# A change to a kernel

A Trainium2 kernel in raw Bass. Each change is traced through the code before it is run; then its result is given, and at the end why.

## The inputs

From the reference program:

~~~python
kernel_name = 'mk_early_fusion_embed_d1_tok_img256_r4_47d7b4'
~~~

The reference program's inputs, by name, type and shape:

~~~text
x: float32 [8, 64, 128, 64]
x_txt: int32 [8, 77]
L0_tok_W: float32 [64, 1152]
L0_txt_leaf_ids: int32 [2048, 8]
L0_txt_op_ids: int32 [2048, 7]
L0_txt_comp_emb: float32 [256, 64]
L0_txt_op_emb: float32 [64, 64]
L0_txt_W_bin: float32 [192, 64]
L0_txt_b_bin: float32 [64]
L0_txt_gamma: float32 [64]
L0_txt_beta: float32 [64]
L0_attn_Lambda_re: float32 [64]
L0_attn_Lambda_im: float32 [64]
L0_attn_P_re: float32 [64]
L0_attn_P_im: float32 [64]
L0_attn_Q_re: float32 [64]
L0_attn_Q_im: float32 [64]
L0_attn_B_re: float32 [64]
L0_attn_B_im: float32 [64]
L0_attn_C_re: float32 [64, 64]
L0_attn_C_im: float32 [64, 64]
L0_attn_step: float32 [1]
L0_attn_D: float32 [1]
L0_attn_W_fc: float32 [64, 64]
L0_attn_b_fc: float32 [64]
L0_attn_ln_g: float32 [64]
L0_attn_ln_b: float32 [64]
L0_ffn_hl_w: float32 [4, 16, 64]
L0_ffn_hl_b: float32 [4, 16]
L0_ffn_wq: float32 [4, 4, 16, 16]
L0_ffn_wk: float32 [4, 16, 16]
L0_ffn_wv: float32 [4, 16, 16]
L0_ffn_gate_w: float32 [4, 4, 64]
L0_ffn_gate_b: float32 [4, 4]
L0_ffn_ln_g: float32 [16]
L0_ffn_ln_b: float32 [16]
L0_ffn_fc1_w: float32 [16, 16]
L0_ffn_fc1_b: float32 [16]
L0_ffn_fc2_w: float32 [16, 16]
L0_ffn_fc2_b: float32 [16]
L0_ffn_fnorm_g: float32 [16]
L0_ffn_fnorm_b: float32 [16]
L0_ffn_fgate_w: float32 [4, 64]
~~~

## The kernel

This version passes the check below. Parts that the changes do not touch are left out, as marked.

~~~python
from contextlib import ExitStack
import numpy as np
import concourse.bass as bass
from concourse import mybir
F32 = mybir.dt.float32
BF16 = mybir.dt.bfloat16
I32 = mybir.dt.int32
ACT = mybir.ActivationFunctionType
ALU = mybir.AluOpType
AX = mybir.AxisListType
RMAX = bass.bass_isa.ReduceOp.max
P = 128
B, C, T, V = 8, 64, 128, 64
D = 64
# ... lines 15 to 20 left out
NA = -(-L // P)
LP = NA * P
# ... lines 23 to 44 left out
class Chain:
    def __init__(self, eng, sem, base=0):
        self.eng, self.sem, self.base, self.n = eng, sem, base, 0
    def done(self, ins):
        ins.then_inc(self.sem, 1)
        self.n += 1
        return self.n
    def wait(self, n=None):
        self.eng.wait_ge(self.sem, self.base + (self.n if n is None else n))
# ... lines 54 to 56 left out
KH = (L + 1) // 2
KC = -(-KH // P)
# ... lines 59 to 68 left out
class Shared:
    def __init__(self, nc, ctx):
        sb = lambda n, s, d=F32: ctx.enter_context(nc.sbuf_tensor(n, s, d))
# ... lines 72 to 91 left out
        self.hraw = sb("w_hraw", [D, NH * NH])
        self.aff = sb("w_aff", [D, 3])
        self.gb = sb("w_gb", [P, HE])
# ... lines 95 to 101 stand in the diff
    TOK = B * TXT
    TT = -(-TOK // P)
    TW = TT * P
    NL = NLEAF + NOP
    PIECES = ((0, 276), (276, 276), (552, 276), (828, L - 828))
    with ExitStack() as ctx:
        sb = lambda n, s, d=F32: ctx.enter_context(nc.sbuf_tensor(n, s, d))
        ps = lambda n, s: ctx.enter_context(nc.psum_tensor(n, s, F32))
        sem = lambda n: ctx.enter_context(nc.semaphore(n))
        ident = w.ident
        h = hh[:].rearrange("p (a b) d -> p a b d", b=B)
# ... lines 113 to 146 left out
        zs = sb("zs", [P, 2 * TW])
        sq1 = sb("sq1", [P, 2 * TW])
        xt = sb("root", [P, TT, D])
        cq = sb("cq", [H1, 2, D])
        cqs = sb("cqs", [H1, 2, D])
        ct = sb("ct", [P, 2, H1])
# ... lines 153 to 155 left out
        tanc = sb("tanc", [P, NC2])
        stepv = sb("stepv", [P, 1])
        dval = sb("dval", [D, 1])
        coef = sb("coef", [P, 4, H1])
# ... lines 160 to 166 stand in the diff
        ust = sb("ust", [P, 4, 16])
        id_d = nc.dram_tensor("id_d", [NL, TW], BF16).ap()
        psy = ps("psy", [P, 2, 512])
        pst = ps("pst", [P, 512])
        ex = ps("ex", [P, 5, 512])
        flat = ex[:].rearrange("p a b -> p (a b)")
        wf = early[:, 0:16 * 2 * C].rearrange("p (d u c) -> p d u c", u=2, c=C)
        kr = early[0:D, 0:KREV]
        tz = shared[:, 0:2 * HC * (LP + D)].rearrange("p (k x) -> p k x", x=LP + D)
        hq = zs[:, 0:16 * D].rearrange("p (n d) -> p n d", d=D)
        k4 = early[:].rearrange("p (c q h) -> p c q h", q=4, h=H1)
        bc = late[:, 0:NL * TW]
        oh0 = late[:, NL * TW:(NL + NLEAF) * TW].rearrange("p (j k) -> p j k", k=TW)
# ... lines 180 to 182 left out
        om, den = (grid[:, i * NC2 * P:(i + 1) * NC2 * P].rearrange("p (c k) -> p c k", k=P) for i in range(2))
# ... lines 184 to 190 left out
        s_w, s_i, s_txt, s_e, s_id = sem("weights_loaded"), sem("ident_loaded"), sem("text_loaded"), sem("edges_loaded"), sem("ids_loaded")
        s_x = [sem("x0_loaded"), sem("x1_loaded"), sem("x2_loaded")]
        s_rows, s_idt, s_bc = sem("id_rows"), sem("ids_spilled"), sem("ids_spread")
        s_c, s_s, s_t, s_tab = sem("c_loaded"), sem("scalars_loaded"), sem("tan_loaded"), sem("tables_loaded")
        g_ready, g_copied = sem("g_ready"), sem("g_copied")
        y_done, y_out, t_done, t_out = sem("y_done"), sem("y_copied"), sem("t_done"), sem("t_copied")
        ye_done, ye_out = sem("ye_done"), sem("ye_copied")
        dve = sem("vector_steps")
        idf_ok, id_turned, idt_ok, oh_ok = sem("ids_ready"), sem("ids_turned"), sem("ids_copied"), sem("onehot_ready")
        comp_ok, tab_t, tab_tc, tab_m, tab_ok = sem("vocabulary_normed"), sem("tab_turned"), sem("tab_turned_copied"), sem("tab_mult"), sem("tab_ready")
        l1_done, l1_out, ss_done, y1_done, op_done, r1_used = (sem(n) for n in ("l1_done", "l1_copied", "squares_summed", "y1_done", "ops_done", "y1_used"))
        l2_ok, l2_t, l2_tc, l3_done = sem("l2_ready"), sem("l2_turned"), sem("l2_copied"), sem("l3_done")
        txt_ok, s_text, pads, pool_ok = sem("text_done"), sem("text_moved"), sem("pads_zero"), sem("pool_steps")
        turned, inv_ok, kdone, kout, ev_ok = sem("c_turned"), sem("inv_ready"), sem("k_done"), sem("k_copied"), sem("spectrum_ready")
        taps, kr_ok, kr_stored = sem("taps_done"), sem("taps_ready"), sem("taps_stored")
        ops_out, u_ok = sem("ops_copied"), sem("rows_normed")
        weights, w_zero = sem("weights"), sem("weights_zeroed")
# ... lines 208 to 210 left out
        with nc.Block() as block:
            @block.sync
            def _(sp):
# ... lines 214 to 269 left out
                for n, q in (("L0_attn_C", "L0_attn_Q"),):
                    for u, part_ in enumerate(("_re", "_im")):
                        for dst, w_ in ((cq, u), (cqs, 1 - u)):
                            sp.dma_start(dst[0:D, w_, :], t[n + part_]).then_inc(s_c, 16)
                            sp.dma_start(dst[D:H1, w_, :], rows(t[q + part_], 1)).then_inc(s_c, 16)
# ... lines 275 to 281 left out
                sp.dma_start(grid[:, 0:NC2 * P], rows(t["c_tanrow"], P)).then_inc(s_t, 16)
# ... lines 283 to 297 left out
                sp.wait_ge(op_done, 2)
                for dst, n in ((cosb, "c_cos"), (sinb, "c_sin")):
                    sp.dma_start(dst[:, 0:KC - 1], t[n][0:(KC - 1) * P].rearrange("(c p) l -> p c l", p=P)).then_inc(s_tab, 16)
                    sp.dma_start(dst[0:KH - (KC - 1) * P, KC - 1], t[n][(KC - 1) * P:KH]).then_inc(s_tab, 16)
# ... lines 302 to 308 left out
                sp.wait_ge(pads, 1)
                sp.wait_ge(txt_ok, 1)
                for b in range(B):
                    k = 0
                    while k < TXT:
                        a, p = divmod(b * TXT + k, P)
                        n = min(TXT - k, P - p)
                        sp.dma_start(h[k:k + n, NA - 1, b, :], xt[p:p + n, a, :]).then_inc(s_text, 16)
                        k += n
                sp.wait_ge(kr_ok, 1)
                sp.dma_start(krev_d, kr).then_inc(kr_stored, 16)
                sp.wait_ge(kr_stored, 16)
                sp.wait_ge(y_done, 2 * B)
                for k in range(2 * HC):
                    o = D * (k % 2)
                    sp.dma_start(tz[o:o + D, k, :], bass.AP(krev_d.tensor, krev_d.offset + k * KREV, [[1, D], [1, LP + D]])).then_inc(s_tz[k], 16)
                sp.wait_ge(s_text, 16 * 12)
                sp.wait_ge(weights, 16 * 82)
            @block.tensor
            def _(pe):
# ... lines 329 to 342 left out
                def half(b, j):
                    pe.wait_ge(s_x[b % 3], 32 * (b // 3) + 32)
                    if b:
                        pe.wait_ge(y_out, 5 * (b - 1) + 2 * (j + 1))
                    for r in range(KB):
                        mm = pe.matmul(psy[:, j, :], g[:, r], x[:, b % 3, 8 * j:8 * j + 8, r * V:(r + 1) * V], start=(r == 0), stop=(r == KB - 1))
                    mm.then_inc(y_done, 1)
                def turn(b):
                    pe.wait_ge(y_out, 5 * b + 5)
                    if b:
                        pe.wait_ge(t_out, b)
                    else:
                        pe.wait_ge(idt_ok, 2)
                    for a in range(8):
                        mm = pe.matmul(pst[:, a * D:(a + 1) * D], y[:, b % 2, 8 * a:8 * a + 8, :], fold[:], start=True, stop=True)
                    mm.then_inc(t_done, 1)
# ... lines 359 to 365 left out
                pe.matmul(ex[0:NOPS, 4, 2 * P + D:3 * P], opt[:], wc[:, 0, :], start=True, stop=False)
                pe.matmul(ex[0:NOPS, 4, 2 * P + D:3 * P], betb[:], w12[:], start=False, stop=True).then_inc(tab_m, 1)
                half(0, 1)
                pe.wait_ge(s_e, 48)
                for r in range(KB):
                    mm = pe.matmul(ex[:, 0, :], g[:, r], xe[:], start=(r == 0), stop=(r == KB - 1))
                mm.then_inc(ye_done, 1)
                turn(0)
                half(1, 0)
                half(1, 1)
                pe.wait_ge(s_c, 16 * 8)
                pe.transpose(ex[:, 1, 0:H1], cq[:], ident[0:H1, 0:H1])
                pe.transpose(ex[:, 1, P:P + H1], cqs[:], ident[0:H1, 0:H1]).then_inc(turned, 1)
                turn(1)
                half(2, 0)
                half(2, 1)
                pe.wait_ge(inv_ok, 1)
                pe.wait_ge(ye_out, 1)
                for c in range(NC2):
                    if c >= 2:
                        pe.wait_ge(kout, c - 1)
                    pe.matmul(ex[:, c % 2, 0:4 * H1], den[:, c, :], coef[:], start=True, stop=True).then_inc(kdone, 1)
                pe.wait_ge(tab_ok, 2)
                pe.wait_ge(oh_ok, 3)
                for bank in (2, 3, 4):
                    q = bank - 2
                    n = 512 if bank < 4 else 256
                    pick = (lambda o, j, s: o[:, j + s * q, 0:512]) if bank < 4 else (lambda o, j, s: o[:, j:j + s + 1:s, 512:TW])
                    for e in range(2):
                        for v, oh in ((0, oh0), (1, oh1)):
                            for k in range(3):
                                for c in range(2):
                                    pe.matmul(ex[D * c:D * c + D, bank, 0:n], tabs[:, k, v, e, :], pick(oh, 2 * c + e, 4), start=(e == 0 and v == 0 and k == 0), stop=False, skip_group_check=True)
                    for k in range(3):
                        for c in range(2):
                            mm = pe.matmul(ex[D * c:D * c + D, bank, 0:n], topb[:, k, 0, :], pick(oho, c, 2), start=False, stop=(k == 2), skip_group_check=True)
                    mm.then_inc(l1_done, 1)
                turn(2)
                half(3, 0)
                half(3, 1)
                pe.wait_ge(kout, NC2)
                for a in range(TT):
                    for q in range(2):
                        n = 2 * a + q
                        for k in range(3):
                            mm = pe.matmul(flat[:, n * D:n * D + D], oho[:, 4 + q, a * P:(a + 1) * P], topb[:, k, 1, :], start=(k == 0), stop=(k == 2))
                mm.then_inc(op_done, 1)
                for a in range(TT):
                    for k in range(3):
                        mm = pe.matmul(flat[:, TW + a * D:TW + a * D + D], oho[:, 6, a * P:(a + 1) * P], topb[:, k, 1, :], start=(k == 0), stop=(k == 2))
                mm.then_inc(op_done, 1)
                turn(3)
                half(4, 0)
                half(4, 1)
                pe.wait_ge(ops_out, 2)
                pe.wait_ge(l1_out, 6)
                for a in range(TT):
                    for q in range(2):
                        n = 2 * a + q
                        mm = pe.matmul(ex[:, 1, P + 2 * n:P + 2 * n + 2], sq1[:, part(a, q):part(a, q) + P], blk2[:], start=True, stop=True)
                mm.then_inc(ss_done, 1)
                for a in range(TT):
                    for q in range(2):
                        n = 2 * a + q
                        mm = pe.matmul(flat[:, 2 * 512 + n * P:2 * 512 + n * P + P], zs[:, part(a, q):part(a, q) + P], wblk[:], start=True, stop=True)
                mm.then_inc(y1_done, 1)
                turn(4)
                half(5, 0)
                half(5, 1)
# ... lines 435 to 462 left out
            def _(act):
                act.wait_ge(pool_ok, 1)
                act.dma_start(ids[:, 0:TT - 1], idv[0:(TT - 1) * P].rearrange("(a p) -> p a", p=P), allow_slow_non_contiguous=True).then_inc(s_id, 16)
                act.dma_start(ids[0:TOK - (TT - 1) * P, TT - 1:TT], idv[(TT - 1) * P:TOK].rearrange("(p o) -> p o", o=1), allow_slow_non_contiguous=True).then_inc(s_id, 16)
# ... lines 467 to 482 left out
                nc.scalar.copy(idt[:, 0:4 * P], ex[0:NL, 4, :]).then_inc(idt_ok, 1)
                nc.scalar.copy(idt[:, 4 * P:TW], pst[0:NL, 0:P]).then_inc(idt_ok, 1)
                def out(b, j):
# ... lines 486 to 489 left out
                    nc.scalar.copy(y[0:D, k, :, 8 * j:8 * j + 8], psy[0:D, j, :].rearrange("p (j v) -> p v j", v=V)).then_inc(y_out, 1)
                    src = psy[D:P, j, :].rearrange("p (j v) -> p v j", v=V)
                    if j == 0:
                        nc.scalar.copy(y[D:P, k, :, 0:7], src[:, :, 1:8]).then_inc(y_out, 1)
                    else:
                        nc.scalar.copy(y[D:P, k, :, 7:15], src).then_inc(y_out, 1)
                def edge(b):
                    nc.scalar.copy(y[D:P, b % 2, :, NP - 1], xe[D:P, b, :]).then_inc(y_out, 1)
                def rows_out(b):
                    act.wait_ge(t_done, b + 1)
                    nc.scalar.copy(h[:, 0:8, b, :], pst[:].rearrange("p (a d) -> p a d", d=D)).then_inc(t_out, 1)
# ... lines 501 to 503 left out
                nc.scalar.copy(xe[D:P].rearrange("p b v -> p (b v)"), ex[D:P, 0, :]).then_inc(ye_out, 1)
                act.wait_ge(ye_out, 1)
# ... lines 506 to 509 left out
                edge(1)
                rows_out(1)
                out(2, 0)
                out(2, 1)
                edge(2)
                for c in range(NC2):
                    act.wait_ge(kdone, c + 1)
                    nc.scalar.copy(k4[:, c].rearrange("p q h -> p (q h)"), ex[:, c % 2, 0:4 * H1]).then_inc(kout, 1)
                act.wait_ge(u_ok, 1)
                for i, n in enumerate((512, 512, 256)):
                    act.wait_ge(l1_done, i + 1)
                    nc.scalar.copy(zs[:, 512 * i:512 * i + n], ex[:, 2 + i, 0:n]).then_inc(l1_out, 1)
                    nc.scalar.activation(sq1[:, 512 * i:512 * i + n], ex[:, 2 + i, 0:n], ACT.Square).then_inc(l1_out, 1)
                rows_out(2)
                out(3, 0)
                out(3, 1)
                edge(3)
                act.wait_ge(op_done, 2)
                nc.scalar.copy(opv[:], flat[:, 0:TW].rearrange("p (n d) -> p n d", d=D)).then_inc(ops_out, 1)
                nc.scalar.copy(xt[:], flat[:, TW:TW + TT * D].rearrange("p (n d) -> p n d", d=D)).then_inc(ops_out, 1)
                rows_out(3)
                out(4, 0)
                out(4, 1)
                edge(4)
                rows_out(4)
                out(5, 0)
# ... lines 536 to 538 left out
                nc.scalar.copy(tt, flat[:, 0:TW].rearrange("p (a k) -> p a k", k=P)).then_inc(l2_tc, 1)
# ... lines 540 to 549 left out
            def _(pool):
# ... lines 551 to 556 left out
                pool.memset(h[64:128, NA - 1], 0.0).then_inc(pads, 1)
                pool.wait_ge(pads, 1)
            @block.vector
            def _(v):
# ... lines 561 to 578 left out
                v.wait_ge(s_rows, 32 * TT)
# ... lines 580 to 643 left out
                for q in range(2):
# ... lines 645 to 650 left out
                    else:
                        last.then_inc(inv_ok, 1)
                def normed(count, a0, a1, b0, b1):
                    n, m = (a1 - a0) * (b1 - b0), b1 - b0
                    src, dst = h[:, a0:a1, b0:b1, :], ut[:, :, a0:a1, b0:b1].rearrange("p d a b -> p a b d")
                    cut = lambda x: x[:, 0:n].rearrange("p (a b) d -> p a b d", b=m)
                    row = lambda i: ust[:, i, 0:n]
                    one(red(row(0).rearrange("p (a b) -> p a b", b=m), src, AX.X, ALU.add))
                    one(ts(row(1), row(0), -1.0 / D, None, ALU.mult))
                    one(op(cut(hc), src, bcast(row(1).rearrange("p (a b) -> p a b", b=m), D), ALU.add))
                    one(op(hq[:, 0:n], hc[:, 0:n], hc[:, 0:n], ALU.mult))
                    one(red(row(0), hq[:, 0:n], AX.X, ALU.add))
                    one(ts(row(2), row(0), 1.0 / D, EPS, ALU.mult, ALU.add))
                    inverse_root(nc, ch, row(3), row(2), row(1))
                    op(dst, cut(hc), bcast(row(3).rearrange("p (a b) -> p a b", b=m), D), ALU.mult).then_inc(u_ok, 1)
                    v.wait_ge(u_ok, count)
                v.wait_ge(t_out, 2)
                normed(1, 0, 8, 0, 2)
                v.wait_ge(kout, NC2)
# ... lines 670 to 700 left out
                op(od[:], t2[:, 0:KC], t2[:, KC:], ALU.subtract).then_inc(ev_ok, 1)
# ... lines 702 to 707 left out
                v.wait_ge(ops_out, 2)
# ... lines 709 to 713 left out
                op(sq1[:, 0:TW].rearrange("p (n d) -> p n d", d=D), z2, bcast(st[:, 3, 0:2 * TT], D), ALU.mult).then_inc(l2_ok, 1)
# ... lines 715 to 717 left out
                normed(2, 0, 8, 2, 4)
                v.wait_ge(l3_done, 1)
                z3, q3 = z2[:, 0:TT], tq[:, 0:TT]
                one(op(z3, ex[:, 2, 0:TT * D].rearrange("p (n d) -> p n d", d=D), xt[:], ALU.add))
                one(op(q3, z3, z3, ALU.mult))
                one(red(st[:, 0, 0:TT], q3, AX.X, ALU.add))
                one(ts(st[:, 2, 0:TT], st[:, 0, 0:TT], 1.0 / D, EPS, ALU.mult, ALU.add))
                inverse_root(nc, ch, st[:, 3, 0:TT], st[:, 2, 0:TT], st[:, 1, 0:TT])
                one(op(z3, z3, bcast(st[:, 3, 0:TT], D), ALU.mult))
                one(op(z3, z3, bmid(gam[:], TT), ALU.mult))
                one(op(z3, z3, bmid(bet[:], TT), ALU.add))
# ... lines 729 to 737 stand in the diff
                for i in range(2):
                    for u in range(2):
                        o, n = PIECES[2 * i + u]
# ... lines 741 to 747 stand in the diff
    fold = (lambda x: x.rearrange("p (a b) -> p a b", b=cut)) if cut else (lambda x: x)
    ch.step(nc.vector.tensor_reduce(stat[0:p, 0, 0:n], src, AX.X, ALU.add))
    ch.step(nc.vector.tensor_scalar(stat[0:p, 1, 0:n], stat[0:p, 0, 0:n], -1.0 / D, None, ALU.mult))
    ch.step(nc.vector.tensor_tensor(src, src, bcast(stat[0:p, 1, 0:n], D), ALU.add))
    ch.step(nc.vector.tensor_tensor(tmp, src, src, ALU.mult))
    ch.step(nc.vector.tensor_reduce(stat[0:p, 0, 0:n], tmp, AX.X, ALU.add))
# ... lines 754 to 760 stand in the diff
    NI = D // (2 * HC)
    BY_DVE, BY_ACT = (0, 2, 3, 4, 6), (1, 5, 7)
# ... lines 763 to 766 left out
    with ExitStack() as ctx:
        sb = lambda n, s, d=F32: ctx.enter_context(nc.sbuf_tensor(n, s, d))
        ps = lambda n, s: ctx.enter_context(nc.psum_tensor(n, s, F32))
        sem = lambda n: ctx.enter_context(nc.semaphore(n))
# ... lines 771 to 790 left out
        dve, split = sem("u_steps"), sem("bias_steps")
        tz_ok = [sem(f"taps{k}_doubled") for k in range(2 * HC)]
        s_f = sem("fold_loaded")
        ub_ok = [sem("u0_copied"), sem("u1_copied")]
        cdone = [sem(f"conv{k}_done") for k in range(2 * HC)]
        cout = [sem("conv0_copied"), sem("conv1_copied")]
# ... lines 797 to 803 stand in the diff
        with nc.Block() as block:
            @block.sync
            def _(sp):
# ... lines 807 to 810 left out
                with sp.Fori(1, NI) as it:
                    for k in range(2 * HC):
                        sp.wait_ge(cdone[k], it + 1)
# ... lines 814 to 826 stand in the diff
                    for k in range(2 * HC):
                        g, c = divmod(k, HC)
# ... lines 829 to 833 left out
                        for dl, half in ((0, 0), (2, 1), (1, 0), (4, 1), (3, 0), (6, 1), (5, 0), (8, 1), (7, 0)):
                            o = block_at(1 - dl)
                            pe.matmul(psc[D * half:D * half + D, g, c, :], ub[:, g, c, o:o + D], taps_at(dl),
# ... lines 837 to 868 left out
            def _(act):
# ... lines 870 to 872 left out
                def double(k, n):
                    act.wait_ge(s_tz[k], n * 16 + 16)
                    nc.scalar.copy(tz[away(k), k, shift(k):shift(k) + LP], tz[home(k), k, D - shift(k):D - shift(k) + LP]).then_inc(tz_ok[k], 1)
                def outputs(g, n, c0):
                    act.wait_ge(cdone[g * HC + HC - 1], n + 2)
                    nc.scalar.copy(yc[:, :, :, c0].rearrange("r l s c -> r c s l"), psc[:, g].rearrange("r c (s l) -> r c s l", s=2)).then_inc(cout[g], 1)
                def residual(b):
                    nc.scalar.copy(ul[:].rearrange("p (a b) d -> p b a d", b=B)[:, b], ut[:].rearrange("p d a b -> p b a d")[:, b]).then_inc(ul_ok, 1)
# ... lines 881 to 906 left out
                gelu(2)
                square(1)
# ... lines 909 to 914 stand in the diff
                pool.wait_ge(mh_ok, 1)
                pool.wait_ge(cout[1], NI + 1)
                pool.tensor_tensor(hh[:], hh[:], bmid(w.lnb[:], NG), ALU.add).then_inc(hl_ok, 1)
                pool.wait_ge(hl_ok, 1)
                def root(q):
                    c = slice(GQ * q, GQ * q + GQ)
                    pool.wait_ge(fv, q + 1)
                    pool.tensor_tensor(stat[:, 3, c], stat[:, 2, c], mh[:], ALU.pow).then_inc(fr, 1)
                def finish(q):
                    pool.wait_ge(scaled, q + 1)
                    pool.tensor_tensor(pair(z, q), pair(sq, q), hrow[:, :, 2 * q:2 * q + 2, :], ALU.add).then_inc(h_ok, 1)
                root(0)
# ... lines 927 to 934 stand in the diff
                ch = Chain(v, dve)
                red, tt, ts, cp = nc.vector.tensor_reduce, nc.vector.tensor_tensor, nc.vector.tensor_scalar, nc.vector.tensor_copy
                ch.step(nc.vector.memset(ub, 0.0))
                late = Chain(v, split)
                with v.Fori(0, NI) as it:
                    for g in range(2):
                        v.wait_ge(cdone[g * HC + HC - 1], it + 1)
                        c0 = it * (2 * HC) + g * HC
                        cp(ub[:, g, :, 7 * B:16 * B], ut[:, bass.ds(c0, HC)].rearrange("p c a b -> p c (a b)"))
                        cp(ub[:, g, :, 16 * B:17 * B], ut[:, bass.ds(c0, HC), 0, :]).then_inc(ub_ok[g], 1)
                        for k in range(g * HC, g * HC + HC):
                            if k in BY_DVE:
                                v.wait_ge(s_tz[k], it * 16 + 16)
# ... lines 948 to 980 left out
                def variance(q):
                    v.wait_ge(squared, q + 1)
                    ch.step(red(row(0, q), pair(sq, q), AX.X, ALU.add))
                    ts(row(2, q), row(0, q), 1.0 / D, EPS, ALU.mult, ALU.add).then_inc(fv, 1)
                def scale(q):
                    v.wait_ge(fr, q + 1)
# ... lines 987 to 1005 left out
                v.wait_ge(scaled, NQ)
                v.wait_ge(hl_ok, 1)
                ch.wait()
                tt(pair(z, 3), pair(sq, 3), hrow[:, :, 6:8, :], ALU.add).then_inc(last_ok, 1)
# ... lines 1010 to 1044 left out
def stage_ffn_exact(nc, t, h2d, out, flag_d):
# ... lines 1046 to 1050 left out
    with ExitStack() as ctx:
        sb = lambda n, s, d=F32: ctx.enter_context(nc.sbuf_tensor(n, s, d))
        ps = lambda n, s, d=F32: ctx.enter_context(nc.psum_tensor(n, s, d))
        sem = lambda n: ctx.enter_context(nc.semaphore(n))
# ... lines 1055 to 1068 left out
        hb = sb("hb", [P, NA, D])
# ... lines 1070 to 1073 left out
        xt = sb("xt", [D + 1, LP])
# ... lines 1075 to 1089 left out
        on = sb("on", [P, NA * NH, NE * HD])
# ... lines 1091 to 1107 left out
                 "scored", "exped", "masked", "summed", "sums_copied", "logits", "logits_exped", "gate_exped", "result", "stored", "spilled", "passed", "tile_done", "pool_passed",
# ... lines 1109 to 1131 left out
        with nc.Block() as block:
# ... lines 1133 to 1325 left out
            def _(pool):
                with pool.If(pool.value_load(flag_d, min_val=0, max_val=1) > 0):
# ... lines 1328 to 1335 left out
                    def root(i, it, n):
                        pool.wait_ge(var, it * 3 + i + 2)
                        pool.tensor_tensor(stat[:, 3, 0:n], stat[:, 2, 0:n], mh[:, 0:n], ALU.pow).then_inc(rstd, 1)
# ... lines 1339 to 1372 left out
            def _(v):
                with v.If(v.value_load(flag_d, min_val=0, max_val=1) > 0):
# ... lines 1375 to 1391 left out
                    def take(base):
                        v.wait_ge(full, base + k[0] + 1)
                    def give(ins):
                        ins.then_inc(free, 1)
# ... lines 1396 to 1398 left out
                    v.wait_ge(r_load, 64)
# ... lines 1400 to 1411 left out
                    v.wait_ge(free, JS + 1)
                    with v.Fori(0, B) as it:
# ... lines 1414 to 1416 left out
                        v.wait_ge(h_load, it * 16 + 16)
# ... lines 1418 to 1420 left out
                        for kind, c in PRO:
# ... lines 1422 to 1428 left out
                            else:
# ... lines 1430 to 1434 left out
                                v.wait_ge(parts, it * 9 + i + 1)
# ... lines 1436 to 1449 left out
                        for kind, c in MXJ:
# ... lines 1451 to 1453 left out
                            else:
                                give(cp(mt[:, 8 * P:], psmb[0:3 * HE, 0:P]))
                                v.wait_ge(free, base + k[0] + 1)
# ... lines 1457 to 1472 left out
                        v.wait_ge(free, base + k[0] + 1)
# ... lines 1474 to 1500 left out
                        for kind, c in EPI:
# ... lines 1502 to 1504 left out
                            elif kind == "fc1":
                                s_ = slice(c * FB, (c + 1) * FB)
                                if c == 0:
                                    v.wait_ge(free, base + k[0] + 1)
# ... lines 1509 to 1517 left out
                        v.wait_ge(free, base + k[0] + 1)
# ... lines 1519 to 1534 left out
                        tt(res[:], hb[:], fa, ALU.add).then_inc(result, 1)
                        assert ch.n == NDVE, ch.n
SHIFT = 56.0
SUM_MIN, SUM_MAX = 1e-27, 1e30
VALUE_MAX = 1e10
# ... lines 1540 to 1546 stand in the diff
    groups, at_u = [], 0
    while at_u < NU:
        pair = len({p[2] for bank in units[at_u] for p in bank}) == 2 or (units[at_u][0][0][2] is None and at_u + 1 < NU)
# ... lines 1550 to 1553 left out
    xsrc = lambda b: h2d[b].rearrange("(a p) d -> p a d", p=P)
    with ExitStack() as ctx:
        sb = lambda n, s, d=F32: ctx.enter_context(nc.sbuf_tensor(n, s, d))
        ps = lambda n, s, d=F32: ctx.enter_context(nc.psum_tensor(n, s, d))
        sem = lambda n: ctx.enter_context(nc.semaphore(n))
        ident, blkqb, blkkb, wall, fcw = w.ident, w.blkqb, w.blkkb, w.wall, w.fcw
# ... lines 1560 to 1566 stand in the diff
        statx = sb("b_statx", [P, 4, NA])
        mh = sb("b_mh", [P, 4 * NA])
        xt = sb("b_xt", [D + 1, LP])
# ... lines 1570 to 1599 left out
        pm = sb("b_pm", [D, LP])
        fo = sb("b_fo", [P, NA, BACKW])
        pss = ps("b_pss", [P, 2, UB, QT])
# ... lines 1603 to 1614 stand in the diff
        mk_put = [sem(f"b_mask{n}_put") for n in range(NH)]
        chunks = [(0, 4), (4, 8), (8, 9)]
        tile_of = lambda q0: q0 // QT
        last_unit = {x: max(u for u, un in enumerate(units) for bank in un for p in bank if tile_of(p[3]) == x) for x in range(3)}
        SPAN = NH * NU
        PRO = [(s_, "turn", c) for s_, c in zip((38, 40, 41), chunks)] + [(43, "tok", (0, 8)), (45, "tok", (8, 9))]
# ... lines 1621 to 1673 left out
        with nc.Block() as block:
            @block.sync
            def _(sp):
                for s_, c in ((xn_ok, 1), (exped, 2), (summed, PB), (free, 2), (acc_free, 2), (stored, 16), (spilled, 16), (result, 1)):
                    sp.sem_inc(s_, c)
                for n in range(4):
# ... lines 1680 to 1686 stand in the diff
                    if prev:
                        src = xsrc(d)
                        sp.wait_ge(result, d + 1)
                        sp.dma_start(hr[:], src).then_inc(hr_load, 16)
                    if pro:
                        qk, mt_ = qk_d[c], mt_d[c]
                        sp.wait_ge(parts, c * 9 + 3)
                        sp.sem_inc(sp_passed, 1)
                        sp.dma_start(qk[:, 2 * P:2 * P + D, :].rearrange("t r q -> r t q"), ks[:]).then_inc(spilled, 16)
                        sp.wait_ge(parts, c * 9 + 9)
# ... lines 1697 to 1699 left out
                        sp.wait_ge(bound_ok, c + 1)
# ... lines 1701 to 1704 left out
                        for n in range(NH):
                            if att:
                                sp.wait_ge(scored, p * NUB + (n + 1) * NU)
# ... lines 1708 to 1716 left out
                            sp.wait_ge(mask_ok, 3 * c + 3)
# ... lines 1718 to 1720 left out
                            else:
                                sp.wait_ge(late_ok, 5)
# ... lines 1723 to 1732 left out
                sp.dma_start(flag_d, flag[0:1, 0:1]).then_inc(stored, 16)
                sp.wait_ge(stored, 32 * B + 32)
            @block.tensor
            def _(pe):
                k, first = [0], [0]
                bank = lambda: psm[:, (first[0] + k[0]) % 2, :]
                def job(base, ins):
                    ins().then_inc(full, 1)
                    k[0] += 1
                def gate(base, all_out=False):
                    pe.wait_ge(free, base + k[0] + (2 if all_out else 1))
# ... lines 1744 to 1750 left out
                def scores(p, u):
# ... lines 1752 to 1754 left out
                    pe.wait_ge(exped, p * NUB + u + 1)
# ... lines 1756 to 1762 left out
                    mm.then_inc(scored, 1)
                def sums(p, u):
# ... lines 1765 to 1768 left out
                    if group[0] == 0:
                        pe.wait_ge(vput, p * NH + n + 1)
                    pe.wait_ge(exped, p * NUB + u + 3)
                    if any(dj[g] for g in group):
                        pe.wait_ge(masked, p * NM + (NM // NH) * n + order_m[un])
# ... lines 1774 to 1785 left out
                def fill(base, p, kind, c):
# ... lines 1787 to 1790 left out
                    if kind == "rturn":
                        n, c = c
                        pe.wait_ge(rn_ok, 1)
# ... lines 1794 to 1878 left out
            def _(pool):
                pool.memset(mh[:], -0.5).then_inc(mh_ok, 1)
                pool.wait_ge(mh_ok, 1)
                def root(c, st, lo, hi):
                    pool.wait_ge(var, c)
                    pool.tensor_tensor(st[:, 3, lo:hi], st[:, 2, lo:hi], mh[:, lo:hi], ALU.pow).then_inc(rstd, 1)
# ... lines 1885 to 1931 left out
            def _(v):
# ... lines 1933 to 2015 left out
                half = tmp[:, 2 * NA:3 * NA, :].rearrange("p a (h e d) -> p (a h) e d", h=2, d=HD)
# ... lines 2017 to 2047 left out
                def put_values(n):
                    cp(vop[:, :, n, 0:HD], vnext[:, :, n, :]).then_inc(vput, 1)
                def run(p, att, pro, prev):
# ... lines 2051 to 2054 left out
                    for s in range(SPAN):
# ... lines 2056 to 2066 left out
                        for g, on_ in ((0, att), (1, prev)):
                            if on_ and s == LOGITS[g]:
                                v.wait_ge(free, base + k[0] + 2)
# ... lines 2070 to 2077 left out
                        if att and not prev and s == RNORM[0]:
                            v.wait_ge(r_load, 64)
# ... lines 2080 to 2085 left out
                        if att and not prev and s == RNORM[0] + 3:
                            ch.step(red(stat[:, 0], tmp[:], AX.X, ALU.add))
                            ts(stat[:, 2], stat[:, 0], 1.0 / D, EPS, ALU.mult, ALU.add).then_inc(var, 1)
                        if att and not prev and s == RNORM[2]:
                            v.wait_ge(rstd, roots0 + 2)
                            tt(h4[:], h4[:], bcast(stat[:, 3], D), ALU.mult).then_inc(rn_ok, 1)
                        if prev and s == FXNORM[0]:
                            centred_variance(mix[:], t16, stat, G, HD, FEPS)
                        if prev and s == FXNORM[2]:
                            v.wait_ge(rstd, roots0 + 2)
# ... lines 2096 to 2098 left out
                        if pro and s == XNORM[0]:
                            v.wait_ge(h_load, (p + 2) * 16)
# ... lines 2101 to 2104 left out
                        if pro and s == XNORM[2]:
                            v.wait_ge(rstd, roots0 + 2 * att + 1)
                            tt(xn[:], hb[:], bcast(statx[:, 3], D), ALU.mult).then_inc(xn_ok, 1)
                        if pro:
# ... lines 2109 to 2112 left out
                            if s == CHECK:
                                v.wait_ge(free, base + k[0] + 2)
# ... lines 2115 to 2117 left out
                            if s == BOUND:
                                v.wait_ge(free, base + k[0] + 2)
# ... lines 2120 to 2122 left out
                                ts(mt[:], bound[:], -SHIFT / float(HD) ** 0.5, None, ALU.add).then_inc(bound_ok, 1)
# ... lines 2124 to 2130 left out
                        if s == LASTNORM[0]:
                            v.wait_ge(free, base + k[0] + 2)
                            ch.step(tt(t64, fov, fov, ALU.mult))
                            ch.step(red(stat[:, 0], t64.rearrange("p a n d -> p (a n) d"), AX.X, ALU.add))
                            ts(stat[:, 2], stat[:, 0], 1.0 / HD, FEPS, ALU.mult, ALU.add).then_inc(var, 1)
                        if s == LASTNORM[2]:
                            v.wait_ge(rstd, roots0 + 4 + pro)
# ... lines 2138 to 2152 left out
                        if s == FINISH + 2:
                            ch.step(tt(fx[:], fx[:], bmid(vec[:, 0, :], G), ALU.mult))
                            ch.step(tt(fx[:], fx[:], u64.rearrange("p a n d -> p (a n) d"), ALU.add))
                            v.wait_ge(hr_load, p * 16)
# ... lines 2157 to 2168 left out
                ts(bad[:, 0:1], good[:, 0:1], -1.0, 1.0, ALU.mult, ALU.add).then_inc(flag_ready, 1)
                v.wait_ge(bad_ready, 1)
                cp(flag[:], bad[:, 1:2]).then_inc(flag_ok, 1)
# ... lines 2172 to 2185 stand in the diff
    w = 2 * np.pi * f * t / PATCH
    k = np.arange(KC * P) * (np.arange(KC * P) < KH)
    tan = np.tan(np.pi * k / L)
# ... lines 2189 to 2191 left out
    half = np.repeat([[1.0, 0.0, -1.0, 0.0], [-1.0, -1.0, 0.0, 0.0]], D, 0)
    heads = np.arange(P) // (P // 8)
    center = np.eye(D) - np.kron(np.eye(NH), np.full((HD, HD), 1.0 / HD))
# ... lines 2195 to 2236 left out
~~~

## The check

Each version is built for the chip and then run in the instruction-level simulator with its race detector on. The run must end, and the outputs must be finite and agree with the reference within bounds. A version can fail by a data race, a semaphore race, a deadlock, NaN or inf, wrong values, a read of memory that it has not written, or a refusal by the build. The simulator fills memory that was never written with NaN and refuses most reads of bytes that still belong to an earlier tile.

## Change 1, to the kernel above

~~~diff
--- before.py
+++ after.py
@@ -95,7 +95,7 @@
         self.fgw = sb("w_fgw", [P, NH, D])
         self.cgate = sb("w_cgate", [P, NH])
         self.vec = sb("w_vec", [P, 2, HD])
-def stage_front(nc, t, w, hh, ut, shared, s_tz, krev_d):
+def stage_front(nc, t, w, hh, ut, shared, hb, s_tz, krev_d):
     KB = PATCH * C // P // 2
     NC2 = 2 * KC
     H1 = D + 1
@@ -160,7 +160,7 @@
         tmp = sb("n_tmp", [P, H1])
         sm = sb("sm", [P, 8, NC2])
         grid = sb("grid", [P, 2 * NC2 * P])
-        ev = sb("ev", [P, KC, D])
+        ev = hb[:, 0:KC, :]
         od = sb("od", [P, KC, D])
         opv = sb("opv", [P, 2 * TT, D])
         hc = sb("hc", [P, 16, D])
@@ -729,9 +729,6 @@
                 op(xt[:], z3, bcast(keep[:], D), ALU.mult).then_inc(txt_ok, 1)
                 v.wait_ge(t_out, 6)
                 normed(3, 0, 8, 4, 6)
-                v.wait_ge(s_text, 16 * 12)
-                v.wait_ge(pads, 1)
-                normed(4, 8, 9, 0, 8)
                 ch.done(nc.vector.memset(kr[:, 0:LP - L], 0.0))
                 ch.done(nc.vector.memset(kr[:, LP:KREV], 0.0))
                 v.wait_ge(taps, 2)
@@ -741,7 +738,10 @@
                         one(cp(kr[:, LP - L + o:LP - L + o + n], ex[D * u:D * u + D, 3 + i, 0:n]))
                 op(kr[:, LP - 1:LP], kr[:, LP - 1:LP], dval[:], ALU.add).then_inc(kr_ok, 1)
                 v.wait_ge(t_out, 7)
-                normed(5, 0, 8, 6, 7)
+                normed(4, 0, 8, 6, 7)
+                v.wait_ge(s_text, 16 * 12)
+                v.wait_ge(pads, 1)
+                normed(5, 8, 9, 0, 8)
                 v.wait_ge(t_out, 8)
                 normed(6, 0, 8, 7, 8)
 def norm_rows(nc, v, ch, pool_var, pool_r, which, out, src, tmp, stat, n, p=P, cut=None):
@@ -754,7 +754,7 @@
     nc.vector.tensor_scalar(stat[0:p, 2, 0:n], stat[0:p, 0, 0:n], 1.0 / D, EPS, ALU.mult, ALU.add).then_inc(pool_var, 1)
     v.wait_ge(pool_r, which)
     return ch.done(nc.vector.tensor_tensor(out, *((x.rearrange("p (a b) d -> p a b d", b=cut) if cut else x) for x in (src,)), bcast(fold(stat[0:p, 3, 0:n]), D), ALU.mult))
-def stage_ssm(nc, t, w, hh, ut, shared, s_tz, krev_d, h2d):
+def stage_ssm(nc, t, w, hh, ut, shared, s_tz, krev_d, h2d, hb, h_load):
     NG = NA * B
     NQ = B // 2
     GQ = NG // NQ
@@ -797,7 +797,7 @@
         mh_ok, ul_ok, hl_ok, warm_ok = sem("mh_ready"), sem("residual_ready"), sem("sum_ready"), sem("gelu_loaded")
         wt, wb_ok, turned, y1_ok, fdone, zg, centred, squared, scaled, h_ok, h_out, prepared, psw_out = (sem(x) for x in (
             "w_turned", "w_ready", "y_turned", "y1_ready", "fc_done", "fc_gelu", "z_centred", "z_squared", "z_scaled", "h2_ready", "h2_stored", "prepared", "psw_copied"))
-        fv, fr, last_ok = sem("f_var"), sem("f_rstd"), sem("last_ready")
+        fv, fr, last_ok, last_out = sem("f_var"), sem("f_rstd"), sem("last_ready"), sem("last_stored")
         pair = lambda x, q: x[:].rearrange("p (a b) d -> p a b d", b=B)[:, :, 2 * q:2 * q + 2, :]
         row = lambda i, q: stat[:, i, GQ * q:GQ * q + GQ].rearrange("p (a b) -> p a b", b=2)
         hrow = hh[:].rearrange("p (a b) d -> p a b d", b=B)
@@ -814,13 +814,17 @@
                         c0 = it * (2 * HC) + k
                         sp.dma_start(tz[home(k), k, :], bass.AP(krev_d.tensor, krev_d.offset + c0 * KREV, [[1, D], [1, LP + D]])).then_inc(s_tz[k], 16)
                 for q in range(NQ):
+                    if q == 1:
+                        sp.wait_ge(h_out, 32)
+                        sp.dma_start(hb[:], h2d[0].rearrange("(a p) d -> p a d", p=P)).then_inc(h_load, 16)
                     if q < NQ - 1:
                         sp.wait_ge(h_ok, q + 1)
                     else:
                         sp.wait_ge(last_ok, 1)
-                    for b in range(2 * q, 2 * q + 2):
+                    for b in range(2 * q, 2 * q + (2 if q < NQ - 1 else 1)):
                         sp.dma_start(h2d[b].rearrange("(a p) d -> p a d", p=P), z[:].rearrange("p (a b) d -> p a b d", b=B)[:, :, b, :]).then_inc(h_out, 16)
-                sp.wait_ge(h_out, 16 * B)
+                sp.wait_ge(h_out, 16 * (B - 1))
+                sp.wait_ge(last_out, 16)
             @block.tensor
             def _(pe):
                 with pe.Fori(0, NI) as it:
@@ -909,6 +913,8 @@
                 gelu(3)
                 square(2)
                 square(3)
+                act.wait_ge(last_ok, 1)
+                act.dma_start(h2d[B - 1].rearrange("(a p) d -> p a d", p=P), z[:].rearrange("p (a b) d -> p a b d", b=B)[:, :, B - 1, :]).then_inc(last_out, 16)
             @block.gpsimd
             def _(pool):
                 pool.memset(mh[:], -0.5).then_inc(mh_ok, 1)
@@ -927,8 +933,8 @@
                 root(1)
                 finish(0)
                 root(2)
+                root(3)
                 finish(1)
-                root(3)
                 finish(2)
             @block.vector
             def _(v):
@@ -1540,7 +1546,7 @@
 ROUNDING = 1.0 + 2.0 ** -5
 HALF_BIAS = float(127 << 22)
 KB_ = HD * len(TERMS_Q) + 1
-def stage_ffn_bounded(nc, w, h2d, out, flag_d):
+def stage_ffn_bounded(nc, w, h2d, out, flag_d, hb, h_load):
     UB, PB, LAG = 2, 4, 2
     units = score_units(UB, whole_tiles=True)
     NU = len(units)
@@ -1560,7 +1566,6 @@
         mixer, backm, aff, gb, cgate, vec = w.mixer, w.backm, w.aff, w.gb, w.cgate, w.vec
         resid = sb("b_resid", [P, NA, D])
         h4 = sb("b_h4", [P, 4 * NA, D])
-        hb = sb("b_hb", [P, NA, D])
         xn = sb("b_xn", [P, NA, D])
         tmp = sb("b_tmp", [P, 4 * NA, D])
         stat = sb("b_stat", [P, 4, 4 * NA])
@@ -1603,12 +1608,12 @@
         pso = ps("b_pso", [P, 2, QT])
         psm = ps("b_psm", [P, 2, QT])
         res = sb("b_res", [P, NA, D])
-        names = ("late_ready", "resid_normed", "resid_loaded", "h_loaded", "h_again", "bank_full", "bank_free", "vector_steps",
+        names = ("late_ready", "resid_normed", "resid_loaded", "h_again", "bank_full", "bank_free", "vector_steps",
                  "variance", "rstd", "parts_ready", "mask_ready", "bound_ready", "values_put", "scored", "exped", "masked", "summed",
                  "sums_copied", "logits", "logits_exped", "gate_logits", "gate_exped", "result", "stored", "spilled", "bound_spilled", "passed",
                  "pool_passed", "sp_passed", "mh_ready", "xn_ready", "fx_ready",
                  "flag_ready", "bad_ready", "flag_done", "const_ready")
-        (late_ok, rn_ok, r_load, h_load, hr_load, full, free, dve, var, rstd, parts, mask_ok, bound_ok, vput, scored, exped, masked,
+        (late_ok, rn_ok, r_load, hr_load, full, free, dve, var, rstd, parts, mask_ok, bound_ok, vput, scored, exped, masked,
          summed, acc_free, logit, logit_exp, glogit, gate_exp, result, stored, spilled, bound_spilled, passed, pool_passed, sp_passed,
          mh_ok, xn_ok, fx_ok, flag_ready, bad_ready, flag_ok, const_ok) = (sem("b_" + n) for n in names)
         placed = [sem(f"b_head{n}_placed") for n in range(NH)]
@@ -1680,7 +1685,7 @@
                     sp.dma_start(h4[:, NA * n:NA * (n + 1), :], xsrc(n)).then_inc(r_load, 16)
                 def run(p, att, pro, prev):
                     c, d = p + 1, p - 1
-                    if pro:
+                    if pro and att:
                         src = xsrc(c)
                         sp.wait_ge(xn_ok, c + 1)
                         sp.dma_start(hb[:], src).then_inc(h_load, 16)
@@ -2172,14 +2177,16 @@
 def stages(nc, t, krev_d, h2d, out, flag_d):
     with ExitStack() as ctx:
         w = Shared(nc, ctx)
+        hb = ctx.enter_context(nc.sbuf_tensor("b_hb", [P, NA, D], F32))
+        h_load = ctx.enter_context(nc.semaphore("h_loaded_b"))
         with ExitStack() as mid:
             hh = mid.enter_context(nc.sbuf_tensor("hh", [P, NA * B, D], F32))
             ut = mid.enter_context(nc.sbuf_tensor("ut", [P, D, NA, B], F32))
             shared = mid.enter_context(nc.sbuf_tensor("shared", [P, 3 * NP * 4 * V], F32))
             s_tz = [mid.enter_context(nc.semaphore(f"taps{k}_loaded")) for k in range(2 * HC)]
-            stage_front(nc, t, w, hh, ut, shared, s_tz, krev_d)
-            stage_ssm(nc, t, w, hh, ut, shared, s_tz, krev_d, h2d)
-        stage_ffn_bounded(nc, w, h2d, out, flag_d)
+            stage_front(nc, t, w, hh, ut, shared, hb, s_tz, krev_d)
+            stage_ssm(nc, t, w, hh, ut, shared, s_tz, krev_d, h2d, hb, h_load)
+        stage_ffn_bounded(nc, w, h2d, out, flag_d, hb, h_load)
 def consts():
     t = np.arange(PATCH)[None, :]
     f = np.arange(F)[:, None]
~~~

### Trace

1. Hunks in order.
- `stage_front` gains `hb`.
- `ev` becomes `hb[:, 0:KC, :]` instead of its own tensor.
- `normed` for row block 8 moves from fourth to fifth, and columns 6:7 become fourth.
- `stage_ssm` gains `hb, h_load` and a semaphore `last_out`.
- SP in ssm loads `hb` from `h2d[0]` and stores seven `z` slices.
- ACT stores slice `B - 1`.
- Pool runs `root(3)` before `finish(1)`.
- `stage_ffn_bounded` takes `hb` and `h_load`, drops its own, and loads only under `pro and att`.
- `stages` allocates both at the outer level.

2. Shapes of `ev`. `pool.memset(h[64:128, NA - 1], 0.0)` and the chunks ending `(8, 9)` fit NA = 9. Then KC = 5. `hb` is [128, 9, 64] fp32, so `hb[:, 0:5, :]` has the old shape, with rows of 64 inside a larger row. Does an access pattern do where a tensor stood? `tz`, `kr` and `k4` are already such views and are sliced again. The alias holds.

3. Lifetime of `ev`. DVE makes the spectrum up to `.then_inc(ev_ok, 1)`, and PE reads it for the taps. DVE waits `taps` at 2 before the `kr` copies, which lead to `kr_ok`, on which SP waits. The new write of `hb` comes from SP in the next stage, after `h_ok`. So PE's reads finish on a semaphore path before the load. Nothing printed in ssm touches `hb` otherwise.

4. Space. Front trades an `ev` of 1280 bytes per partition for an `hb` of 2304, which is +1024. Ssm gains 2304, and the ffn stage is level. The total cannot be formed from the printed lines, and growth is small. Semaphores: the front list has roughly sixty names plus a few `s_tz`; one more adds little.

5. Reordered `normed`. Counts run 1, 2, 3, then 4 for (0,8,6,7), 5 for (8,9,0,8), 6 for (0,8,7,8). Each ends `v.wait_ge(u_ok, count)` after one increment, so every wait is exact. ACT's printed wait is `u_ok` at 1 only. Each call has its inputs: count 4 follows `t_out` at 7, so `rows_out(6)` is complete. Count 5 follows `s_text` at 192 and `pads` at 1. Count 6 follows `t_out` at 8. Sizes are n = 8 each, within the 16 of `hc`, `hq` and `ust`.

6. Could delaying the `s_text` wait make a cycle? SP starts the text DMAs after `txt_ok`, which precedes all this on DVE, and only then waits `kr_ok`. DVE now reaches `kr_ok` without `s_text`, which removes a dependence. `taps` was awaited before `t_out` at 7 in both orders.

7. Now the memsets of `kr` come directly after `normed(3)`. `kr` lies over `early`, which is also `k4`. ACT wrote `k4` up to `kout` NC2, which DVE waited for before its spectrum work. DVE's reads of it precede `ev_ok`, followed by `normed(2)`, the text tail and `normed(3)`, each with completion waits. The removed call contributed no wait that `kr` needs. `hq` lies in `zs`, and `normed(3)` already writes it.

8. SP stores in ssm. At q = 0, b = 0 and 1 go out on `h_out`. At q = 1 the wait for 32 falls when only those two DMAs exist, so 32 means both full sixteens. The Trainium skill's DMA page states that only the full increment means all data has landed, and that a DMA reading another's output needs that semaphore awaited before issue. The read of `h2d[0]` is therefore ordered. q = 1 stores 2 and 3, q = 2 stores 4 and 5, q = 3 uses `range(6, 7)`: seven stores, 112 = 16 * 7, matching `16 * (B - 1)`.

9. Slice 7. ACT waits `last_ok` at 1, incremented by the DVE add writing `pair(z, 3)`, columns 6:8. It then stores column 7 into `h2d[7]` with `last_out`, and SP waits 16. Column 6 is read by SP meanwhile; two reads do not conflict. Can ACT stall others? It is its last instruction, after `square(3)`, and `last_ok` needs `scaled` at 4 and `hl_ok`, neither behind this wait. An ACT DMA is HWDGE, which carries a plain fp32 copy.

10. Pool order is now root 0, root 1, finish 0, root 2, root 3, finish 1, finish 2. Does `root(3)` wait for something behind `finish(1)`? It waits `fv` at 4, from `variance(3)`, which waits `squared` at 4, from ACT. `scale(q)` waits `fr`. `finish` increments `h_ok`, whose printed waiter is SP alone, and nothing printed on DVE or ACT waits for SP's stores. Lines 987 to 1005 are left out, so the exact DVE interleaving is unseen. `scaled` at 2 and 3 is met only after `fr` at 2 and 3, given earlier by Pool. Columns `GQ*q` keep roots apart, and `root` and `finish` touch different buffers.

11. The `hb` load may still be in flight when ssm ends. Both `hb` and `h_load` live in the outer context, so neither is released, and `h2d[0]` is only read after that. `s_tz` loads already cross a stage boundary likewise.

12. FFN loading. The first run has p = -1, c = 0 and no `att`, so SP loads nothing. DVE waits `h_load` at `(p + 2) * 16` = 16, which the ssm load supplies. At p = 0, SP waits `xn_ok` at 2: one from `sp.sem_inc`, one from DVE's first `tt(xn[:], hb[:], ...)`. Then it loads `hb`, and DVE waits 32. At p = 6, c = 7: `xn_ok` at 8, `h_load` to 128, DVE waits 8 * 16 = 128. No two loads are in flight together, because each follows the consumption of the previous.

13. Names. Removing `"h_loaded"` and `h_load` from matching places keeps the pairing: `late_ready, resid_normed, resid_loaded, h_again` to `late_ok, rn_ok, r_load, hr_load`. `b_hb` is created once, and `h_loaded_b` collides with no printed name.

14. Weighing. No fault was found. The riskiest new access is the early read of `h2d[0]` into memory that held the spectrum; `sp.wait_ge(h_out, 32)` closes the DRAM side, and `taps` followed by `kr_ok` closes the SBUF side. Residual doubt lies in the SBUF total and the unseen DVE lines of ssm. The forecast is a pass.

Verdict before the run: it passes the check (chance of passing: 88 in 100).

### Result

The version passed the check.

## Why change 1 passed

A near version failed with a semaphore race:

~~~text
SemaphoreRace: Activation (I-2088) increments semaphore 205:h2_stored from 64 to 80 and is not ordered after SP (I-1589)'s wait for it >= 32, which can be met by SP (I-1586) (incremented it to 16), SP (I-1587) (incremented it to 32) and also by SP (I-1587) (incremented it to 32) and this update: on hardware the wait may pass after either.
~~~

From that version to this one (the hunks that bear on the fault; 5 others are left out):

~~~diff
--- before.py
+++ after.py
@@ -798,5 +798,5 @@
         wt, wb_ok, turned, y1_ok, fdone, zg, centred, squared, scaled, h_ok, h_out, prepared, psw_out = (sem(x) for x in (
             "w_turned", "w_ready", "y_turned", "y1_ready", "fc_done", "fc_gelu", "z_centred", "z_squared", "z_scaled", "h2_ready", "h2_stored", "prepared", "psw_copied"))
-        fv, fr, last_ok = sem("f_var"), sem("f_rstd"), sem("last_ready")
+        fv, fr, last_ok, last_out = sem("f_var"), sem("f_rstd"), sem("last_ready"), sem("last_stored")
         pair = lambda x, q: x[:].rearrange("p (a b) d -> p a b d", b=B)[:, :, 2 * q:2 * q + 2, :]
         row = lambda i, q: stat[:, i, GQ * q:GQ * q + GQ].rearrange("p (a b) -> p a b", b=2)
@@ -824,5 +824,6 @@
                     for b in range(2 * q, 2 * q + (2 if q < NQ - 1 else 1)):
                         sp.dma_start(h2d[b].rearrange("(a p) d -> p a d", p=P), z[:].rearrange("p (a b) d -> p a b d", b=B)[:, :, b, :]).then_inc(h_out, 16)
-                sp.wait_ge(h_out, 16 * B)
+                sp.wait_ge(h_out, 16 * (B - 1))
+                sp.wait_ge(last_out, 16)
             @block.tensor
             def _(pe):
@@ -914,5 +915,5 @@
                 square(3)
                 act.wait_ge(last_ok, 1)
-                act.dma_start(h2d[B - 1].rearrange("(a p) d -> p a d", p=P), z[:].rearrange("p (a b) d -> p a b d", b=B)[:, :, B - 1, :]).then_inc(h_out, 16)
+                act.dma_start(h2d[B - 1].rearrange("(a p) d -> p a d", p=P), z[:].rearrange("p (a b) d -> p a b d", b=B)[:, :, B - 1, :]).then_inc(last_out, 16)
             @block.gpsimd
             def _(pool):
~~~

The weakest place is `sp.wait_ge(h_out, 32)`, after which SP loads `hb` from `h2d[0]`. It means "slices 0 and 1 are stored" only if nothing else can supply its 32. In this version `h_out` is raised by SP's stores alone, and slices 2 to 6 are issued after the wait. ACT's store of slice `B - 1` ends in `.then_inc(last_out, 16)`. ACT waits only for `last_ok`, so nothing orders its store after SP's wait or after the two stores which that wait counts.

The near version put that store on `h_out`. Its message names the pair: Activation I-2088 is not ordered after SP I-1589's wait for 32, which I-1586 and I-1587 can meet, but so can I-1587 and I-2088. I-1586 is then likely slice 0's store, still unlanded while `h2d[0]` is read into `hb`. In the reported run I-2088 moved the count from 64 to 80; the message is about what else may happen on hardware.

The differing lines that remove it are the new `last_out`, ACT's increment, and SP's end waits, `16 * (B - 1)` = 112 plus `last_out` at 16. The rule comes from the message; the Trainium skill's DMA page agrees, warning that two DMAs in flight on one semaphore can fill each other's count.

The trace in hindsight. The forecast was right. Steps 8 and 9 decided it, but never joined the separate `last_out` to the wait for 32.

Step 8 is false in "only those two DMAs exist": ACT's slice 7 store may already be in flight, and the two are alone only on `h_out`. Step 14 credits `sp.wait_ge(h_out, 32)` without naming `last_out`.

The counts hold on recount: seven SP stores give 112, and `h_load` reaches 16 + 7 * 16 = 128.

Step 3 (PE's tap reads), step 7 (uses of `k4` and `zs`), step 10 (DVE order) and step 12 (`run` starting at p = -1) rested on left-out lines. The pass settles these, and the SBUF total in step 4, for the checker.

To carry over. When a store moves to another queue while a wait counts the earlier stores in mid-stream, check whether that store increments the same semaphore while ordered neither after the wait nor after the increments which the wait counts.
